# A change to a kernel

A Trainium2 kernel in raw Bass. Each change is traced through the code before it is run; then its result is given, and at the end why.

## The inputs

From the reference program:

~~~python
kernel_name = 'mk_decoder_postln_d1_seqx_r8_d9b96c'
~~~

The reference program's inputs, by name, type and shape:

~~~text
x: float32 [1, 1024, 128]
ctx_1024: float32 [1, 6404, 128]
L0_attn_U: float32 [128, 32]
L0_xattn_Wq: float32 [128, 128]
L0_xattn_bq: float32 [128]
L0_xattn_Wk: float32 [128, 128]
L0_xattn_bk: float32 [128]
L0_xattn_Wv: float32 [128, 128]
L0_xattn_bv: float32 [128]
L0_xattn_Wo: float32 [128, 128]
L0_xattn_bo: float32 [128]
L0_ffn_clip_x: float32 [1]
L0_ffn_clip_down: float32 [1]
L0_ffn_w_gate: float32 [352, 128]
L0_ffn_w_up: float32 [352, 128]
L0_ffn_w_down: float32 [128, 352]
~~~

## The kernel

This version passes the check below. Parts that the changes do not touch are left out, as marked.

~~~python
from contextlib import ExitStack
import concourse.bass as bass
from concourse import mybir
F32 = mybir.dt.float32
BF16 = mybir.dt.bfloat16
I32 = mybir.dt.int32
ALU = mybir.AluOpType
ACT = mybir.ActivationFunctionType
AX = mybir.AxisListType
P = 128
D = 128
R = 32
T = 1024
TQ = T // P
HQ = 512
# ... lines 16 to 18 left out
CT = 3
NC = NT // CT
CK = CT * P
H = 16
# ... lines 23 to 35 stand in the diff
LAST_BPC = LAST_UNITS // BU
BPP = (NC - 1) * BPC + LAST_BPC
BLOCKS = PHASES * BPP
# ... lines 39 to 48 left out
def decoder_layer(nc, x, ctx_in, U, Wq, bq, Wk, bk, Wv, bv, Wo, bo, clip_x, clip_down,
                  w_gate, w_up, w_down, out, score_limit=SCORE_LIMIT):
    stack = ExitStack()
    with stack:
        def sb(name, shape, dt=F32):
            return stack.enter_context(nc.sbuf_tensor(name, shape, dt))
        def sem(name):
            return stack.enter_context(nc.semaphore(name))
        k_parts_dram = nc.dram_tensor("k_parts_dram", [NC, 3, P, CK], BF16, kind="Internal")
        q_parts_dram = nc.dram_tensor("q_parts_dram", [2, 3, P, HQ], BF16, kind="Internal")
        shift_dram = nc.dram_tensor("shift_dram", [2, NG, 3, G, HQ], BF16, kind="Internal")
        ps = stack.enter_context(nc.psum_tensor("ps", [P, 8, 512], F32))
        ACC = [6, 7]
        ident = sb("ident", [P, P])
        ident_bf = sb("ident_bf", [P, P], BF16)
# ... lines 64 to 90 left out
        o_t = sb("o_t", [P, T])
# ... lines 92 to 105 left out
        q_parts = sb("q_parts", [P, 2, 3, HQ], BF16)
        qf = sb("qf", [P, 2, HQ])
        qr = sb("qr", [P, 2, HQ])
        k_abs = sb("k_abs", [P, NC])
        q_abs = sb("q_abs", [P, 2])
        kq_max = sb("kq_max", [P, 3])
# ... lines 112 to 124 stand in the diff
        shift_parts = sb("shift_parts", [16, 3, P], BF16)
        w_gu = sb("w_gu", [P, 2, IT, D])
# ... lines 127 to 150 left out
        x_loaded, u_loaded, w_loaded, ffn_w_loaded = (
            sem("x_loaded"), sem("u_loaded"), sem("w_loaded"), sem("ffn_w_loaded"))
        ctx_loaded = [sem(f"ctx_loaded{i}") for i in range(4)]
        w_turned, wo_loaded, x1_bo_ready = sem("w_turned"), sem("wo_loaded"), sem("x1_bo_ready")
        consts_ready, pe_consts_ready = sem("consts_ready"), sem("pe_consts_ready")
        dve_step, act_step, pool_step = sem("dve_step"), sem("act_step"), sem("pool_step")
        pe_setup, dve_setup, act_setup = sem("pe_setup"), sem("dve_setup"), sem("act_setup")
        dist_done, attn_e_ready, attn_o_done = sem("dist_done"), sem("attn_e_ready"), sem("attn_o_done")
        ctx_turned, ctx_t_ready = sem("ctx_turned"), sem("ctx_t_ready")
        k_projected, v_projected = sem("k_projected"), sem("v_projected")
        kf_ready, k_hi_ready, k_r_ready, k_mid_ready = (
            sem("kf_ready"), sem("k_hi_ready"), sem("k_r_ready"), sem("k_mid_ready"))
        k_parts_ready, v_ready, k_abs_ready = sem("k_parts_ready"), sem("v_ready"), sem("k_abs_ready")
        k_parts_written = [sem(f"k_parts_written{i}") for i in range(4)]
        q_parts_ready, q_parts_written = sem("q_parts_ready"), sem("q_parts_written")
        zero_shift_written, shift_written = sem("zero_shift_written"), sem("shift_written")
        flag_ready = sem("flag_ready")
        k_loaded = [sem(f"k_loaded{i}") for i in range(KS)]
# ... lines 169 to 175 stand in the diff
        pe_tail, dve_tail, act_tail = sem("pe_tail"), sem("dve_tail"), sem("act_tail")
        out_written = sem("out_written")
        class Chain:
            def __init__(self, engine, semaphore):
                self.engine, self.semaphore, self.count = engine, semaphore, 0
            def step(self, instruction):
                self.count += 1
                instruction.then_inc(self.semaphore, 1)
                self.engine.wait_ge(self.semaphore, self.count)
# ... lines 185 to 187 left out
        ctx_rows = ctx_flat[0:(NT - 1) * P, :].rearrange("(p j) d -> p j d", j=NT - 1)
        def row_bc(ap):
# ... lines 190 to 213 stand in the diff
                    n = half * NG + g
                    load_q(sp, 0, half, bass.ds(g * 32, 32), g, g_q_loaded, g_turned, n + 1)
                    with sp.Fori(0, NC) as c:
                        load_k(sp, 1, c, bass.ds(g * 32, 32), g_k_loaded,
                               g_scores_done, n * (NC * G) + c * G + 1)
                    dst = shift_dram[half, g, 0, :, :]
                    offsets = [sp.snap(dst.offset + j * (G * HQ)) for j in range(3)]
# ... lines 221 to 250 left out
        def general_shift_pe(pe):
            pe.sem_inc(g_scores_done, 1)
# ... lines 253 to 265 stand in the diff
                             ).then_inc(g_turned, 1)
        @block.sync
        def _(sp):
# ... lines 269 to 293 left out
            sp.wait_ge(consts_ready, 1)
            sp.dma_start(shift_dram[:].rearrange("a g j k t -> (a g) (j k t)"),
                         bass.AP(zeros_bf[0:8, :].tensor, zeros_bf[0:8, :].offset,
# ... lines 297 to 307 stand in the diff
                    sp.wait_ge(ctx_turned, c0 + (k - 3))
                    load_ctx(c0, k)
# ... lines 310 to 328 left out
            sp.wait_ge(scores_done, AHEAD)
# ... lines 330 to 333 left out
            def all_written():
                for slot in range(4):
                    sp.wait_ge(k_parts_written[slot], 16 * len(range(slot, NC, 4)))
# ... lines 337 to 370 stand in the diff
        @block.gpsimd
        def _(pool):
            chain = Chain(pool, pool_step)
            chain.step(pool.memset(ident[:], 0.0))
            chain.step(pool.affine_select(out=ident[:], in_=ident[:], compare_op=ALU.not_equal,
# ... lines 376 to 383 left out
            pool.memset(n_sel[:, R:R + 1], -0.5)
            pool.memset(y_lhs[R:R + 1, :], 1.0).then_inc(pe_consts_ready, 1)
# ... lines 386 to 394 stand in the diff
                                   ALU.subtract).then_inc(k_parts_ready, 1)
            for k in range(4):
# ... lines 397 to 407 left out
            pool.memset(q_op[:], 0.0).then_inc(consts_ready, 1)
            pool.memset(ones_row[:], 1.0)
            pool.memset(ones_sq[:], 1.0).then_inc(probs_ready, 2)
# ... lines 411 to 417 left out
            pool.wait_ge(dve_setup, V_X1)
            pool.tensor_tensor(
# ... lines 420 to 425 stand in the diff
            act.dma_start(u_sb[:], U).then_inc(u_loaded, 16)
            act.dma_start(wk_sb[:], Wk).then_inc(w_loaded, 16)
# ... lines 428 to 433 left out
            act.activation(y_sq[:], y_rhs[0:R, :], ACT.Square).then_inc(act_setup, 1)
            def turn_ctx(c0, k, first):
# ... lines 436 to 438 left out
                act.activation(ctx_t[:, k % 2, :], ps[:, k % 2, 0:CK], ACT.Copy).then_inc(ctx_t_ready, 1)
# ... lines 440 to 480 left out
            act.activation(o_t[:], ps[:, 4:6, :], ACT.Copy).then_inc(act_setup, 1)
# ... lines 482 to 487 left out
            act.activation(x_t[:], ps[:, 6:8, :], ACT.Copy).then_inc(act_setup, 1)
            prepare(4, 3, False, True)
            for half in range(2):
# ... lines 491 to 493 left out
                act.activation(q_parts[:, half, 0, :], qf[:, half, :], ACT.Copy).then_inc(act_setup, 1)
# ... lines 495 to 504 left out
            with act.Fori(0, BLOCKS // NP) as r:
                for s in range(NP):
# ... lines 507 to 516 stand in the diff
                for j in range(DVE_ROWS, TQ):
                    last = act.activation(target[:, j, :], res[:, j, :], ACT.Identity,
# ... lines 519 to 521 left out
            act.activation(rstd[:], mean_var[:, :, 1], ACT.Sqrt, bias=eps_col[:]).then_inc(act_tail, 1)
            norm(TAIL_NORM2, x2).then_inc(act_tail, 1)
            act.preload_act_table(ACT.Silu)
            act.wait_ge(dve_tail, TAIL_S2)
            act.activation(x2_t[:, HQ:T], ps[:, 1, :], ACT.Identity, scale=act_s[:, 1:2],
                           bias=round_col[:]).then_inc(act_tail, 1)
            for rows, a, b in ISPANS:
                for i in range(a, b):
                    act.wait_ge(pe_tail, TAIL_GU + 2 * i)
                    act.wait_ge(dve_tail, TAIL_XQ)
                    bank = 4 * (i % 2)
                    act.activation(silu[0:rows, i, :], ps[0:rows, bank:bank + 2, :], ACT.Silu,
                                   scale=gu_s[0:rows, 0, i:i + 1]).then_inc(act_tail, 1)
            act.preload_act_table(ACT.Sqrt)
            act.wait_ge(dve_tail, TAIL_S3)
            for rows, i in ((P, 1), (I - 2 * P, 2)):
                act.activation(h_f[0:rows, i, :], h_f[0:rows, i, :], ACT.Identity,
                               scale=act_s[0:rows, 3:4], bias=round_col[0:rows, :]).then_inc(act_tail, 1)
            act.wait_ge(dve_tail, TAIL_VAR3)
            act.activation(rstd[:], mean_var[:, :, 1], ACT.Sqrt, bias=eps_col[:]).then_inc(act_tail, 1)
            norm(TAIL_NORM3, res).then_inc(act_tail, 1)
            act.wait_ge(act_tail, ACT_OUT)
# ... lines 544 to 558 left out
        def _(dve):
# ... lines 560 to 563 left out
            dve.tensor_copy(y_rhs[0:R, :], ps[0:R, 6:8, :].rearrange("p b t -> p (b t)")
                            ).then_inc(dve_setup, 1)
            dve.wait_ge(pe_setup, SETUP_BIAS)
# ... lines 567 to 573 stand in the diff
                dve.tensor_tensor(
                    v_all[:, bass.ds((c0 + k) * CT, CT), :, 0:DH],
                    ps[:, 4 + kk, 0:CK].rearrange("p (j h d) -> p j h d", j=CT, d=DH),
                    bass.AP(bv_bc[:].tensor, bv_bc[:].offset,
                            [list(bv_bc[:].ap[0]), [0, CT], [DH, H], [1, DH]]),
                    ALU.add).then_inc(v_ready, 1)
# ... lines 580 to 661 left out
            def largest():
# ... lines 663 to 665 left out
                dve.tensor_tensor(kq_max[:, 2:3], kq_max[:, 0:1], kq_max[:, 1:2], ALU.mult
                                  ).then_inc(dve_setup, 1)
            split(NC - 1, 0, False, largest)
# ... lines 669 to 675 stand in the diff
                              ).then_inc(flag_ready, 1)
# ... lines 677 to 721 stand in the diff
                chain.step(dve.tensor_tensor(res[:, 4 * b:4 * b + 4, :].rearrange("p j d -> p (j d)"),
                                             ps[:, WO_BANKS[b], :],
                                             x1_bo[:, 4 * b:4 * b + 4, :].rearrange("p j d -> p (j d)"),
# ... lines 725 to 730 stand in the diff
                    wt = ps[:, 5, :].bitcast(BF16)
                    for n in range(2):
# ... lines 733 to 736 left out
            for rows, a, b in ISPANS:
                dve.tensor_copy(w_dn_t[0:rows, a:b, :].rearrange("p a b -> p (a b)"),
                                wt[0:rows, a * P:b * P]).then_inc(dve_tail, 1)
            def norm(std, target):
                dve.wait_ge(act_tail, std)
                chain.step(dve.reciprocal(rstd[:], rstd[:]))
                dve.scalar_tensor_tensor(out=shift[:], in0=mean_var[:, :, 0], scalar=-1.0, in1=rstd[:],
                                         op0=ALU.mult, op1=ALU.mult).then_inc(dve_tail, 1)
# ... lines 745 to 747 left out
            dve.wait_ge(act_tail, ACT_X2)
            def global_scale(column, signal):
                dve.wait_ge(pe_tail, signal)
                dve.tensor_reduce(gmax_row[:, column:column + 1], ps[0:1, 2, 0:P], AX.X, ALU.max
                                  ).then_inc(dve_tail, 1)
                dve.wait_ge(pe_tail, signal + 1)
# ... lines 754 to 767 left out
            dve.wait_ge(act_tail, ACT_XR)
# ... lines 769 to 771 left out
            for rows, a, b in ISPANS:
                for i in range(a, b):
                    dve.wait_ge(pe_tail, TAIL_GU + 2 * i + 1)
                    dve.wait_ge(act_tail, ACT_SILU + i)
                    bank = 4 * (i % 2) + 2
                    dve.scalar_tensor_tensor(
                        out=h_f[0:rows, i, :], in0=ps[0:rows, bank:bank + 2, :].rearrange("p b t -> p (b t)"),
                        scalar=gu_s[0:rows, 1, i:i + 1], in1=silu[0:rows, i, :],
                        op0=ALU.mult, op1=ALU.mult).then_inc(dve_tail, 1)
# ... lines 781 to 789 left out
            for rows, i in ((P, 0), (P, 1), (I - 2 * P, 2)):
                if i:
                    dve.wait_ge(act_tail, ACT_HR + i - 1)
# ... lines 793 to 796 left out
            for b in range(2):
                js = slice(4 * b, 4 * b + 4)
                dve.wait_ge(pe_tail, TAIL_DOWN + b)
# ... lines 800 to 810 left out
        def _(pe):
            pe.wait_ge(pe_consts_ready, 1)
            pe.wait_ge(x_loaded, 16)
            for j in range(TQ):
                last = pe.transpose(ps[:, j // 4, P * (j % 4):P * (j % 4) + P], x_nat[:, j, :], ident[:])
            last.then_inc(pe_setup, 1)
            pe.wait_ge(u_loaded, 16)
            pe.wait_ge(dve_setup, V_XT)
            for b in range(2):
# ... lines 820 to 826 stand in the diff
                if not (first and k < 2):
                    pe.wait_ge(ctx_t_ready, c0 + (k - 1))
                for j in range(CT):
                    last = pe.transpose(ps[:, k % 2, P * j:P * j + P], ctx_nat[:, k % 4, j, :], ident[:])
                last.then_inc(ctx_turned, 1)
            def project(c0, k, first):
                pe.wait_ge(ctx_t_ready, c0 + (k + 1))
                if not (first and k < 2):
                    pe.wait_ge(kf_ready, c0 + (k - 1))
                    pe.wait_ge(v_ready, c0 + (k - 1))
# ... lines 837 to 872 left out
            pe.wait_ge(v_ready, 4)
# ... lines 874 to 899 left out
            for half in range(2):
                pe.matmul(ps[:, 6 + half, :], wq_turned[:], x_t[:, HQ * half:HQ * half + HQ],
                          start=True, stop=True).then_inc(pe_setup, 1)
            with pe.Fori(2, NC // 4) as r:
                for k in range(4):
                    prepare(r * 4, k)
# ... lines 906 to 913 stand in the diff
            for j in range(CT):
                last = pe.transpose(ps[:, 0, P * j:P * j + P], ctx_nat[:, 0, j, :], ident[:])
# ... lines 916 to 919 left out
            pe.transpose(ps[0:1, 1, 0:P], kq_max[:, 2:3], ident[:]).then_inc(pe_setup, 1)
# ... lines 921 to 989 stand in the diff
                    for c in range(2, 2 + KS):
# ... lines 991 to 1017 stand in the diff
                for i in range(a, b):
                    for n in range(2):
                        pe.transpose(wt[:, n * 512 + i * P:n * 512 + i * P + rows],
                                     w_gu_q[0:rows, n, i, :], ident_bf[0:rows, 0:rows])
            wt = ps[:, 3, :].bitcast(BF16)
            for rows, a, b in ISPANS:
                for i in range(a, b):
# ... lines 1025 to 1030 stand in the diff
            for j in range(TQ):
                pe.transpose(ps[:, j // 4, P * (j % 4):P * (j % 4) + P], x2[:, j, :], ident[:])
            def spread_max(column, at, first):
                pe.wait_ge(dve_tail, at)
                pe.transpose(ps[0:1, 2, 0:P], gmax[:, column:column + 1], ident[:]).then_inc(pe_tail, 1)
                pe.wait_ge(dve_tail, at + 1)
                pe.matmul(ps[:, 2, P:P + 1], ones_row[:], gmax_row[:, first:first + 1], start=True,
                          stop=True).then_inc(pe_tail, 1)
            spread_max(0, TAIL_GM2, 0)
            pe.wait_ge(dve_tail, TAIL_XQ)
            for rows, a, b in ISPANS:
                for i in range(a, b):
                    if i >= 2:
                        pe.wait_ge(dve_tail, TAIL_GU_FREE + i - 1)
                    for n in range(2):
# ... lines 1046 to 1049 left out
                        last.then_inc(pe_tail, 1)
            spread_max(4, TAIL_GM3, 1)
            pe.wait_ge(dve_tail, TAIL_HQ + IT - 1)
            for j in range(TQ):
# ... lines 1054 to 1058 left out
                if j % 4 == 3:
                    last.then_inc(pe_tail, 1)
W_LOADS = 16 * 6
FFN_LOADS = 16 * 7
# ... lines 1063 to 1077 stand in the diff
def kernel(**inputs):
    import numpy as _np
# ... lines 1080 to 1093 left out
~~~

## The check

Each version is built for the chip and then run in the instruction-level simulator with its race detector on. The run must end, and the outputs must be finite and agree with the reference within bounds. A version can fail by a data race, a semaphore race, a deadlock, NaN or inf, wrong values, a read of memory that it has not written, or a refusal by the build. The simulator fills memory that was never written with NaN and refuses most reads of bytes that still belong to an earlier tile. The race detector takes semaphore waits and drains, with what follows from them, as order. Queue order serves between TensorE's matmuls and transposes, except in the row-tile case below; on another engine it does not order a compute instruction's write after an earlier compute instruction's read, whatever the distance. It also counts as data races, when nothing orders them, two engines on one PSUM bank and 32-partition quadrant, reads included; two matmuls from different row tiles of one tiling mode into one bank and quadrant; and two Pool instructions in which different Q7 cores both read or both write the same 16 partitions, the cores being counted from each operand's start partition. A wait on an engine's compute instruction covers its earlier compute instructions. Most reads of SBUF or PSUM bytes last written under another tensor's name are refused, padding included.

## Change 1, to the kernel above

~~~diff
--- before.py
+++ after.py
@@ -23,13 +23,19 @@
 DH = D // H
 G = 4
 NG = H // G
-KR = 96
+R2 = 2
+G2 = G // R2
+KR = 59
+W2 = P // R2
+K_LOAD = 16 * 3 * R2
+Q_LOAD = 16 * 4 * R2
 BU = 3
 KS = 4
 BPC = CT * G // BU
 NP = 8
 VPC = 4
 AHEAD = 5
+V_AHEAD = 2 * VPC
 DVE_ROWS = 5
 PHASES = NG * (T // HQ)
 LAST_UNITS = (CT - 1) * G + 1
@@ -112,13 +118,17 @@
         bound = sb("bound", [1, D])
         flag = sb("flag", [1, 1], I32)
         v_all = sb("v_all", [P, NT, H, DH + 1])
-        k_op = sb("k_op", [P, KS, G, CK], BF16)
-        q_op = sb("q_op", [P, 2, G, HQ], BF16)
+        k_op = sb("k_op", [P, KS, G2, CK], BF16)
+        q_op = sb("q_op", [P, 2, G2, HQ], BF16)
         v_op = sb("v_op", [P, 2, CT, G * (DH + 1)])
         probs = sb("probs", [P, NP, BU, 512])
         acc_sb = sb("acc_sb", [P, HQ])
-        att_rden = sb("att_rden", [P, 4, G])
-        att = sb("att", [P, 4, PHASES + 1, G, DH])
+        acc_t = sb("acc_t", [P, HQ // R, R])
+        att_rden = sb("att_rden", [P, HQ // R])
+        att_t = sb("att_t", [P, HQ // R, R])
+        att_rows = sb("att_rows", [P, HQ])
+        last_rden = sb("last_rden", [P, 4, G])
+        last_att = sb("last_att", [P, 4, G, DH])
         row_max = sb("row_max", [P, 4, G])
         chunk_max = sb("chunk_max", [P, 4, G])
         shift_f = sb("shift_f", [16, 2, P])
@@ -169,7 +179,8 @@
         q_loaded = [sem("q_loaded0"), sem("q_loaded1")]
         v_staged = sem("v_staged")
         scores_done, probs_ready, values_done = sem("scores_done"), sem("probs_ready"), sem("values_done")
-        acc_copied, acc_turned, acc_free = sem("acc_copied"), sem("acc_turned"), sem("acc_free")
+        acc_free, acc_step = sem("acc_free"), sem("acc_step")
+        att_ready, o_written = sem("att_ready"), sem("o_written")
         g_k_loaded, g_q_loaded = sem("g_k_loaded"), sem("g_q_loaded")
         g_scores_done, g_max_taken = sem("g_scores_done"), sem("g_max_taken")
         g_turned, g_shift_step = sem("g_turned"), sem("g_shift_step")
@@ -190,24 +201,34 @@
             v = ap.rearrange("(a n) -> a n", a=1)
             return bass.AP(v.tensor, v.offset, [[0, P], [1, ap.shape[0]]])
         block = stack.enter_context(nc.Block())
-        def load_k(sp, slot, chunk, group, signal, counter, count):
-            src = k_parts_dram[chunk, 0, group, :].rearrange("(d k) t -> d (k t)", k=G)
-            offsets = [sp.snap(src.offset + a * (P * CK)) for a in range(3)]
-            sp.wait_ge(counter, count)
-            for a in range(3):
-                sp.dma_start(k_op[32 * a:32 * a + 24, slot, :, :].rearrange("p k t -> p (k t)"),
-                             bass.AP(src.tensor, offsets[a], [[0, 3]] + [list(v) for v in src.ap])
-                             ).then_inc(signal, 16)
-        def load_q(sp, slot, half, group_rows, group, signal, counter=None, count=None):
-            src = q_parts_dram[half, 0, group_rows, :].rearrange("(d k) t -> d (k t)", k=G)
-            src = bass.AP(src.tensor, sp.snap(src.offset), [[P * HQ, 3]] + [list(v) for v in src.ap])
+        def load_k(sp, slot, chunk, group, signal, counter=None, count=None):
+            src = k_parts_dram[chunk, 0, group, :]
+            rows = P // (NG * R2)
+            starts = [sp.snap(src.offset + r * (rows * CK)) for r in range(R2)]
             if counter is not None:
                 sp.wait_ge(counter, count)
-            for a in range(3):
-                sp.dma_start(q_op[32 * a:32 * a + 24, slot, :, :].rearrange("p k t -> p (k t)"),
-                             src).then_inc(signal, 16)
-            sp.dma_start(q_op[24:27, slot, :, :].rearrange("p k t -> p (k t)"),
-                         shift_dram[half, group].rearrange("j k t -> j (k t)")).then_inc(signal, 16)
+            for r in range(R2):
+                for a, b, parts in ((0, 24, 3), (24, 40, 2), (40, 56, 2)):
+                    sp.dma_start(k_op[W2 * r + a:W2 * r + b, slot, :, :].rearrange("p i t -> p (i t)"),
+                                 bass.AP(src.tensor, starts[r],
+                                         [[P * CK, parts], [G2 * CK, DH], [1, G2 * CK]])
+                                 ).then_inc(signal, 16)
+        def load_q(sp, slot, half, group_rows, group, signal, counter=None, count=None):
+            src = q_parts_dram[half, 0, group_rows, :]
+            rows = P // (NG * R2)
+            starts = [[sp.snap(src.offset + n * (P * HQ) + r * (rows * HQ)) for r in range(R2)]
+                      for n in range(3)]
+            if counter is not None:
+                sp.wait_ge(counter, count)
+            for r in range(R2):
+                for n, (a, b, copies) in enumerate(((0, 24, 3), (24, 40, 2), (40, 56, 2))):
+                    sp.dma_start(q_op[W2 * r + a:W2 * r + b, slot, :, :].rearrange("p i t -> p (i t)"),
+                                 bass.AP(src.tensor, starts[n][r],
+                                         [[0, copies], [G2 * HQ, DH], [1, G2 * HQ]])
+                                 ).then_inc(signal, 16)
+                sp.dma_start(q_op[W2 * r + 56:W2 * r + 59, slot, :, :].rearrange("p i t -> p (i t)"),
+                             shift_dram[half, group, :, G2 * r:G2 * r + G2, :].rearrange("j i t -> j (i t)")
+                             ).then_inc(signal, 16)
         def general_shift_sp(sp):
             with sp.Fori(0, 2) as half:
                 with sp.Fori(0, NG) as g:
@@ -253,13 +274,14 @@
             pe.sem_inc(g_turned, 1)
             with pe.Fori(0, 2 * NG) as n:
                 with pe.Fori(0, NC) as c:
-                    pe.wait_ge(g_q_loaded, 64 * n + 64)
-                    pe.wait_ge(g_k_loaded, n * (48 * NC) + c * 48 + 48)
+                    pe.wait_ge(g_q_loaded, n * Q_LOAD + Q_LOAD)
+                    pe.wait_ge(g_k_loaded, n * (K_LOAD * NC) + c * K_LOAD + K_LOAD)
                     for k in range(G):
+                        a, i = W2 * (k // G2), k % G2
                         pe.wait_ge(g_max_taken, n * (2 * NC * G + 1) + c * (2 * G) + (2 * k + 1))
                         for j in range(4):
-                            last = pe.matmul(ps[:, j, 0:CK], q_op[0:KR, 0, k, P * j:P * j + P],
-                                             k_op[0:KR, 1, k, :], start=True, stop=True)
+                            last = pe.matmul(ps[:, j, 0:CK], q_op[a:a + KR, 0, i, P * j:P * j + P],
+                                             k_op[a:a + KR, 1, i, :], start=True, stop=True)
                         last.then_inc(g_scores_done, 1)
                 pe.wait_ge(g_max_taken, n * (2 * NC * G + 1) + (2 * NC * G + 1))
                 pe.transpose(ps[0:16, 4, 0:P], row_max[:].rearrange("p j k -> p (j k)"), ident[:]
@@ -297,11 +319,7 @@
                                  [list(zeros_bf[0:8, :].ap[0]), [0, 3 * G], [1, HQ]])
                          ).then_inc(zero_shift_written, 16)
             sp.wait_ge(k_parts_written[0], 16)
-            for a in range(3):
-                src = k_parts_dram[0, a, 0:32, :].rearrange("(d k) t -> d (k t)", k=G)
-                sp.dma_start(k_op[32 * a:32 * a + 24, 0, :, :].rearrange("p k t -> p (k t)"),
-                             bass.AP(src.tensor, src.offset, [[0, 3]] + [list(v) for v in src.ap])
-                             ).then_inc(k_loaded[0], 16)
+            load_k(sp, 0, 0, slice(0, 32), k_loaded[0])
             with sp.Fori(2, NC // 4) as r:
                 c0 = r * 4
                 for k in range(4):
@@ -337,34 +355,35 @@
             sp.wait_ge(flag_ready, 1)
             with sp.If(sp.value_load(flag[0:1, 0:1]) > 0):
                 all_written()
-                sp.wait_ge(k_loaded[1], 48)
+                sp.wait_ge(k_loaded[1], K_LOAD)
                 general_shift_sp(sp)
                 sp.wait_ge(shift_written, 48 * 2 * NG)
                 load_q(sp, 0, 0, slice(0, 32), 0, g_q_loaded, g_turned, 2 * NG + 1)
                 load_k(sp, 1, 1, slice(0, 32), g_k_loaded, g_scores_done, 2 * NG * NC * G + 1)
             all_written()
-            with sp.Fori(0, 2) as half:
-                for ph in range(NG):
-                    f0 = half * (NG * BPP) + ph * BPP
-                    def load(slot, before, chunk, group):
-                        load_k(sp, slot, chunk, slice(32 * group, 32 * group + 32), k_loaded[slot],
-                               scores_done, before + AHEAD)
-                    def next_phase(group):
-                        for k in range(KS):
-                            done = BPP if k == KS - 1 else (NC - KS + k + 1) * BPC
-                            load((ph + 1 + k) % KS, f0 + done, k, group)
-                    with sp.Fori(0, NC // KS - 1) as r:
-                        for k in range(KS):
-                            load((ph + k) % KS, f0 + r * (KS * BPC) + (k + 1) * BPC, r * KS + (k + KS), ph)
-                    load(ph % KS, f0 + (NC - KS) * BPC, NC - 1, ph)
-                    if ph < NG - 1:
-                        load_q(sp, 1 - ph % 2, half, slice(32 * ph + 32, 32 * ph + 64), ph + 1,
-                               q_loaded[1 - ph % 2])
-                        next_phase(ph + 1)
-                    else:
-                        with sp.If(half < 1):
-                            load_q(sp, 1 - ph % 2, 1, slice(0, 32), 0, q_loaded[1 - ph % 2])
-                            next_phase(0)
+            for ph in range(PHASES):
+                half, g = divmod(ph, NG)
+                f0 = ph * BPP
+                def load(slot, before, chunk, group):
+                    load_k(sp, slot, chunk, slice(32 * group, 32 * group + 32), k_loaded[slot],
+                           scores_done, before + AHEAD)
+                with sp.Fori(0, NC // KS - 1) as r:
+                    for k in range(KS):
+                        load((ph + k) % KS, f0 + r * (KS * BPC) + (k + 1) * BPC, r * KS + (k + KS), g)
+                load(ph % KS, f0 + (NC - KS) * BPC, NC - 1, g)
+                if ph < PHASES - 1:
+                    after = (g + 1) % NG
+                    load_q(sp, 1 - ph % 2, (ph + 1) // NG, slice(32 * after, 32 * after + 32), after,
+                           q_loaded[1 - ph % 2])
+                    for k in range(KS):
+                        done = BPP if k == KS - 1 else (NC - KS + k + 1) * BPC
+                        load((ph + 1 + k) % KS, f0 + done, k, after)
+                if ph:
+                    half, g = divmod(ph - 1, NG)
+                    sp.wait_ge(att_ready, ph)
+                    for k in range(G):
+                        sp.dma_start(o_t[32 * g + DH * k:32 * g + DH * k + DH, HQ * half:HQ * half + HQ],
+                                     att_rows[32 * k:32 * k + DH, :]).then_inc(o_written, 16)
             sp.wait_ge(dve_tail, TAIL_OUT)
             sp.dma_start(out_rows[:, 0:DVE_ROWS, :], res[:, 0:DVE_ROWS, :]).then_inc(out_written, 16)
             sp.wait_ge(out_written, 32)
@@ -386,9 +405,11 @@
             pool.wait_ge(pe_consts_ready, 1)
             for w, turned in ((wk_sb, wk_turned), (wq_sb, wq_turned), (bias_rows, bias_turned)):
                 pool.wait_ge(w_loaded, W_LOADS)
-                pool.tensor_copy(turned[:].rearrange("p (g d k) -> p g d k", g=NG, k=G),
-                                 w[:].rearrange("p (g k d) -> p g d k", g=NG, k=G)
-                                 ).then_inc(w_turned, 1)
+                for r in range(R2):
+                    pool.tensor_copy(
+                        turned[:].rearrange("p (g r d i) -> p g r d i", g=NG, r=R2, i=G2)[:, :, r],
+                        w[:].rearrange("p (g i r d) -> p g r d i", g=NG, r=R2, i=G2)[:, :, r]
+                        ).then_inc(w_turned, 1)
             def third_part(c0, k):
                 pool.wait_ge(k_mid_ready, c0 + (k + 1))
                 pool.tensor_tensor(k_parts[:, k % 4, 2, :], kr[:, k % 4, :], k_parts[:, k % 4, 1, :],
@@ -420,6 +441,18 @@
                 x1_bo[:], x1[:],
                 bass.AP(bo_bc[:].tensor, bo_bc[:].offset, [list(bo_bc[:].ap[0]), [0, TQ], [1, D]]),
                 ALU.add).then_inc(x1_bo_ready, 1)
+            def stage(slot, m, tile, head):
+                pool.wait_ge(v_ready, NC + 1)
+                pool.wait_ge(values_done, m * VPC + VPC)
+                pool.tensor_copy(
+                    v_op[:, slot].rearrange("p j (h d) -> p j h d", h=G),
+                    v_all[:, bass.ds(tile, CT), head:head + G, :]).then_inc(v_staged, 1)
+            for ph in range(PHASES):
+                m, head = ph * NC, ph % NG * G
+                stage(m % 2, m, 0, head)
+                with pool.Fori(0, NC // 2) as r:
+                    stage((m + 1) % 2, m + r * 2 + 1, r * (2 * CT) + CT, head)
+                    stage(m % 2, m + r * 2 + 2, r * (2 * CT) + 2 * CT, head)
         @block.scalar
         def _(act):
             chain = Chain(act, act_step)
@@ -507,10 +540,9 @@
                     act.wait_ge(scores_done, r * NP + (s + 1 + AHEAD))
                     act.activation(probs[:, s], ps[:, 3 * (s % 2):3 * (s % 2) + 3, :], ACT.Exp,
                                    scale=SCALE).then_inc(probs_ready, 1)
-            for half in range(2):
-                act.wait_ge(pe_tail, TAIL_ATT_T[half])
-                act.activation(o_t[:, HQ * half:HQ * half + HQ], ps[:, half, :], ACT.Copy
-                               ).then_inc(act_tail, 1)
+            act.wait_ge(pe_tail, TAIL_ATT_T)
+            act.activation(o_t[32 * (NG - 1):P, HQ:T], ps[32 * (NG - 1):P, 1, :], ACT.Copy
+                           ).then_inc(act_tail, 1)
             act.preload_act_table(ACT.Sqrt)
             def norm(signal, target):
                 act.wait_ge(dve_tail, signal)
@@ -567,7 +599,6 @@
             dve.tensor_copy(bias_cols[:], ps[:, 5, 0:2]).then_inc(dve_setup, 1)
             dve.tensor_copy(y_lhs[0:R, :], ps[0:R, 6:8, :].rearrange("p b t -> p (b t)")
                             ).then_inc(dve_setup, 1)
-            dve.memset(att_rden[:], 1.0).then_inc(acc_free, 1)
             def split(c0, k, first, between=None):
                 kk = k % 2
                 dve.wait_ge(v_projected, c0 + (k + 1))
@@ -669,7 +700,7 @@
             dve.wait_ge(v_ready, NC)
             dve.wait_ge(pe_setup, SETUP_BOUND)
             chain.step(dve.tensor_reduce(bound[:, 0:H],
-                                         ps[0:1, 1, 0:D].rearrange("p (g d k) -> p g k d", d=DH, k=G),
+                                         ps[0:1, 1, 0:D].rearrange("p (x d i) -> p x i d", d=DH, i=G2),
                                          AX.X, ALU.add))
             chain.step(dve.tensor_reduce(bound[:, H:H + 1], bound[:, 0:H], AX.X, ALU.max))
             dve.tensor_scalar(flag[:], bound[:, H:H + 1], score_limit / SCALE, None, ALU.is_gt
@@ -677,45 +708,28 @@
             dve.wait_ge(flag_ready, 1)
             with dve.If(dve.value_load(flag[0:1, 0:1]) > 0):
                 general_shift_dve(dve)
-            def stage(slot, m, tile, head):
-                dve.wait_ge(values_done, m * VPC + 1)
-                dve.tensor_copy(
-                    v_op[:, slot].rearrange("p j (h d) -> p j h d", h=G),
-                    v_all[:, bass.ds(tile, CT), head:head + G, :]).then_inc(v_staged, 1)
-            def copy_acc(parity, m):
-                dve.wait_ge(values_done, m * VPC + (VPC + 1))
-                dve.tensor_copy(acc_sb[:], ps[:, ACC[parity], :]).then_inc(acc_copied, 1)
-            def divide_acc(slot, parity, count):
-                dve.wait_ge(acc_turned, count)
-                turned = ps[:, ACC[parity], :].rearrange("p (j k d) -> p j k d", j=4, k=G)
-                dve.reciprocal(att_rden[:], turned[:, :, :, DH]).then_inc(acc_copied, 1)
-                dve.wait_ge(acc_copied, 2 * count)
-                rden = att_rden[:].rearrange("p j k -> p (j k)")
-                dve.tensor_tensor(
-                    att[:, :, bass.ds(slot, 1)].rearrange("p j o k d -> p j (o k) d"),
-                    turned[:, :, :, 0:DH],
-                    bass.AP(rden.tensor, rden.offset, [list(rden.ap[0]), [G, 4], [1, G], [0, DH]]),
-                    ALU.mult).then_inc(acc_free, 1)
             dve.tensor_tensor(v_all[:, NT - 1].rearrange("p (g k) d -> p g k d", k=G),
                               v_all[:, NT - 1].rearrange("p (g k) d -> p g k d", k=G),
                               bass.AP(last_rows[:].tensor, last_rows[:].offset,
                                       [list(last_rows[:].ap[0]), [0, NG], [1, G], [0, DH + 1]]),
                               ALU.mult).then_inc(v_ready, 1)
-            dve.wait_ge(v_ready, NC + 1)
-            with dve.Fori(0, 2) as half:
-                for ph in range(NG):
-                    m = half * (NG * NC) + ph * NC
-                    even, head = ph % 2, ph * G
-                    stage(even, m, 0, head)
-                    copy_acc(1 - even, m)
-                    stage(1 - even, m + 1, CT, head)
-                    divide_acc(half * NG + ph, 1 - even, half * NG + (ph + 1))
-                    with dve.Fori(1, NC // 2) as r:
-                        stage(even, m + r * 2, r * (2 * CT), head)
-                        stage(1 - even, m + r * 2 + 1, r * (2 * CT) + CT, head)
-                    stage(even, m + (NC - 1), (NC - 1) * CT, head)
-            copy_acc(1, PHASES * NC)
-            divide_acc(PHASES, 1, PHASES + 1)
+            def add_acc(ph):
+                dve.wait_ge(values_done, V_AHEAD + VPC * NC * (ph + 1))
+                acc_chain.step(dve.tensor_copy(acc_sb[:], ps[:, ACC[0], :]))
+                acc_chain.step(dve.tensor_tensor(acc_sb[:], acc_sb[:], ps[:, ACC[1], :], ALU.add))
+            acc_chain = Chain(dve, acc_step)
+            for ph in range(PHASES - 1):
+                add_acc(ph)
+                acc_chain.step(dve.transpose(acc_t[:].rearrange("p n d -> p (n d)"), acc_sb[:]))
+                dve.sem_inc(acc_free, 1)
+                acc_chain.step(dve.reciprocal(att_rden[:], acc_t[:, :, DH]))
+                acc_chain.step(dve.tensor_tensor(
+                    att_t[:, :, 0:DH], acc_t[:, :, 0:DH],
+                    bass.AP(att_rden[:].tensor, att_rden[:].offset,
+                            [list(att_rden[:].ap[0]), [1, HQ // R], [0, DH]]), ALU.mult))
+                if ph:
+                    dve.wait_ge(o_written, 16 * G * ph)
+                dve.transpose(att_rows[:], att_t[:].rearrange("p n d -> p (n d)")).then_inc(att_ready, 1)
             dve.wait_ge(x1_bo_ready, 1)
             for b in range(2):
                 dve.wait_ge(pe_tail, TAIL_WO[b])
@@ -725,6 +739,15 @@
                                              ALU.add))
                 last = spread(dve, range(4 * b, 4 * b + 4))
                 if b == 0:
+                    add_acc(PHASES - 1)
+                    dve.wait_ge(pe_tail, TAIL_ACC_T)
+                    turned = ps[:, 0, :].rearrange("p (j k d) -> p j k d", j=4, k=G)
+                    acc_chain.step(dve.reciprocal(last_rden[:], turned[:, :, :, DH]))
+                    rden = last_rden[:].rearrange("p j k -> p (j k)")
+                    dve.tensor_tensor(
+                        last_att[:], turned[:, :, :, 0:DH],
+                        bass.AP(rden.tensor, rden.offset, [list(rden.ap[0]), [G, 4], [1, G], [0, DH]]),
+                        ALU.mult).then_inc(att_ready, 1)
                     dve.wait_ge(pe_tail, TAIL_DN_BC)
                     dve.tensor_copy(dn_bc[:], ps[:, 4, 0:D]).then_inc(dve_tail, 1)
                     dve.wait_ge(pe_tail, TAIL_W_T)
@@ -820,7 +843,7 @@
                 last = pe.matmul(ps[0:R, 6 + b, :], u_sb[:], x_t[:, HQ * b:HQ * b + HQ],
                                  start=True, stop=True)
             last.then_inc(pe_setup, 1)
-            pe.wait_ge(w_turned, 3)
+            pe.wait_ge(w_turned, 3 * R2)
             pe.transpose(ps[:, 5, 0:2], bias_turned[:], ident[0:2, 0:2]).then_inc(pe_setup, 1)
             def turn(c0, k, first):
                 pe.wait_ge(ctx_loaded[k % 4], c0 * 4 + 16)
@@ -906,8 +929,8 @@
             pe.wait_ge(act_setup, ACT_Q + 1)
             pe.wait_ge(consts_ready, 1)
             pe.matmul(ps[:, ACC[0], :], zeros_bf[:, 0:P], zeros_bf[:], start=True, stop=True
-                      ).then_inc(values_done, VPC + 1)
-            pe.matmul(ps[:, ACC[1], :], ident_bf[:], k_op[:, 1].rearrange("p k t -> p (k t)")[:, 0:HQ],
+                      ).then_inc(values_done, V_AHEAD)
+            pe.matmul(ps[:, ACC[1], :], ident_bf[:], k_op[:, 1].rearrange("p i t -> p (i t)")[:, 0:HQ],
                       start=True, stop=True).then_inc(scores_done, AHEAD)
             pe.wait_ge(ctx_loaded[0], 16 * (NC // 4) + 32)
             pe.wait_ge(ctx_t_ready, NC - 2)
@@ -921,69 +944,78 @@
             pe.wait_ge(flag_ready, 1)
             with pe.If(pe.value_load(flag[0:1, 0:1]) > 0):
                 general_shift_pe(pe)
-                pe.wait_ge(g_q_loaded, 64 * (2 * NG + 1))
-                pe.wait_ge(g_k_loaded, 48 * (2 * NG * NC + 1))
+                pe.wait_ge(g_q_loaded, Q_LOAD * (2 * NG + 1))
+                pe.wait_ge(g_k_loaded, K_LOAD * (2 * NG * NC + 1))
             pe.wait_ge(v_ready, NC)
             pe.wait_ge(kf_ready, NC)
+            def score(kslot, q, bank, j, k, a):
+                i, r = divmod(k, R2)
+                return pe.matmul(ps[a:a + P // G, bank, :],
+                                 k_op[W2 * r:W2 * r + KR, kslot, i, P * j + a:P * j + a + P // G],
+                                 q_op[W2 * r:W2 * r + KR, q, i, :], start=True, stop=True,
+                                 skip_group_check=True)
             def scores(kslot, q, ph, last_chunk, s):
-                for u in range(BU):
-                    bank = BU * ((ph * BPP + s) % 2) + u
+                banks = [BU * ((ph * BPP + s) % 2) + u for u in range(BU)]
+                packed = last_chunk and s == LAST_BPC - 1
+                if packed:
+                    for k in range(0, G, R2):
+                        score(kslot, q, banks[BU - 1], CT - 1, k, P // G * k)
+                for u in range(BU - packed):
                     j, k = divmod(s * BU + u, G)
-                    if last_chunk and j == CT - 1:
-                        for k in range(G):
-                            a = P // G * k
-                            last = pe.matmul(ps[a:a + P // G, bank, :],
-                                             k_op[0:KR, kslot, k, P * j + a:P * j + a + P // G],
-                                             q_op[0:KR, q, k, :], start=True, stop=True,
-                                             skip_group_check=True)
-                    else:
-                        last = pe.matmul(ps[:, bank, :], k_op[0:KR, kslot, k, P * j:P * j + P],
-                                         q_op[0:KR, q, k, :], start=True, stop=True)
+                    for a in range(0, P, P // G):
+                        last = score(kslot, q, banks[u], j, k, a)
+                if packed:
+                    for k in range(1, G, R2):
+                        last = score(kslot, q, banks[BU - 1], CT - 1, k, P // G * k)
                 last.then_inc(scores_done, 1)
-            def values(slot, ph, first_block, j, last_chunk, first=False, a=0, b=HQ):
+            def values(slot, first_block, j, last_chunk, count=1, first=False, a=0, b=HQ):
+                packed = last_chunk and j == CT - 1
                 for k in range(G):
-                    block, u = divmod(j * G + (0 if last_chunk and j == CT - 1 else k), BU)
-                    last = pe.matmul(ps[32 * k:32 * k + DH + 1, ACC[ph % 2], a:b],
-                                     v_op[:, slot, j, (DH + 1) * k:(DH + 1) * (k + 1)],
-                                     probs[:, (first_block + block) % NP, u, a:b], start=first,
-                                     stop=True, skip_group_check=True)
-                last.then_inc(values_done, 2 if last_chunk and j == CT - 1 else 1)
+                    block, u = divmod(j * G + (0 if packed else k), BU)
+                    for h in range(R2):
+                        if packed and h != k // G2:
+                            continue
+                        last = pe.matmul(ps[32 * k:32 * k + DH + 1, ACC[h], a:b],
+                                         v_op[W2 * h:W2 * h + W2, slot, j, (DH + 1) * k:(DH + 1) * (k + 1)],
+                                         probs[W2 * h:W2 * h + W2, (first_block + block) % NP, u, a:b],
+                                         start=first, stop=True, skip_group_check=True)
+                last.then_inc(values_done, count)
             def chunk(ph, c, i=None, reach=0):
                 m = ph * NC + c
-                slot, q = m % 2, ph % 2
+                q = ph % 2
                 f = ph * BPP + c * BPC
                 def at(count, step):
-                    return count if i is None else i * (reach * step) + count
+                    return count if i is None else pe.to_reg(i * (reach * step) + count)
+                def wait(signal, count):
+                    if i is not None:
+                        pe.wait_ge(consts_ready, 1)
+                    pe.wait_ge(signal, count)
                 for s in range(LAST_BPC if c == NC - 1 else BPC):
-                    pe.wait_ge(probs_ready, at(f + s + 1, BPC))
+                    wait(probs_ready, at(f + s + 1, BPC))
                     scores(m % KS, q, ph, c == NC - 1, s)
                     if s == 2 and m + 1 < PHASES * NC:
-                        pe.wait_ge(k_loaded[(m + 1) % KS], at(48 * ((m + 1) // KS + 1), 48 // KS))
-                    if s == (2 if c == NC - 1 else 3):
-                        pe.wait_ge(v_staged, at(m + 1, 1))
-                    if s == 3:
-                        if c == 0:
-                            pe.wait_ge(acc_free, ph + 1)
-                        values(slot, ph, f, 0, False, first=c == 0)
-                    elif c == 0 and ph == 0:
-                        pass
-                    elif c == 0:
-                        values(1 - slot, ph - 1, f - LAST_BPC, s, True)
-                    elif s == 1:
-                        values(1 - slot, ph, f - BPC, 2, False)
+                        wait(k_loaded[(m + 1) % KS], at(K_LOAD * ((m + 1) // KS + 1), K_LOAD // KS))
+                    if m == 0:
+                        continue
+                    if s == 0:
+                        wait(v_staged, at(m, 1))
+                    slot = 1 - m % 2
+                    if c == 0:
+                        if s < CT:
+                            values(slot, f - LAST_BPC, s, True, count=2 if s == 1 else 1)
+                    elif c == NC - 1:
+                        values(slot, f - BPC, s, False, count=2 if s == 1 else 1)
+                    elif s == 0:
+                        if c == 1 and ph:
+                            pe.wait_ge(acc_free, ph)
+                        values(slot, f - BPC, 0, False, first=c == 1)
+                    elif s == 3:
+                        values(slot, f - BPC, 2, False)
                     else:
-                        values(1 - slot, ph, f - BPC, 1, False, a=s * (HQ // 4), b=(s + 2) * (HQ // 4))
-                    if c == 1 and s == 2:
-                        turn_acc(1 - q, ph + 1)
-            def turn_acc(parity, count):
-                pe.wait_ge(acc_copied, 2 * count - 1)
-                for j in range(4):
-                    last = pe.transpose(ps[:, ACC[parity], P * j:P * j + P], acc_sb[:, P * j:P * j + P],
-                                        ident[:])
-                last.then_inc(acc_turned, 1)
-            pe.wait_ge(k_loaded[0], 48)
+                        values(slot, f - BPC, 1, False, a=(s - 1) * (HQ // 2), b=s * (HQ // 2))
+            pe.wait_ge(k_loaded[0], K_LOAD)
             for ph in range(PHASES):
-                pe.wait_ge(q_loaded[ph % 2], 64 * (ph // 2 + 1))
+                pe.wait_ge(q_loaded[ph % 2], Q_LOAD * (ph // 2 + 1))
                 chunk(ph, 0)
                 chunk(ph, 1)
                 with pe.Fori(0, (NC - 5) // KS) as i:
@@ -991,27 +1023,23 @@
                         chunk(ph, c, i, KS)
                 for c in range(NC - 3, NC):
                     chunk(ph, c)
-            for j in range(CT):
-                pe.wait_ge(probs_ready, BLOCKS + min(j + 1, 2))
-                values((PHASES * NC - 1) % 2, PHASES - 1, BLOCKS - LAST_BPC, j, True)
-            def turn_att(half):
-                for st in range(4):
-                    last = pe.transpose(ps[:, half, P * st:P * st + P],
-                                        att[:, st, 1 + 4 * half:5 + 4 * half].rearrange(
-                                            "p g k d -> p (g k d)"), ident[:])
-                last.then_inc(pe_tail, 1)
             def project_out(half):
-                pe.wait_ge(act_tail, half + 1)
                 for st in range(4):
                     j = 4 * half + st
                     last = pe.matmul(ps[:, WO_BANKS[half], P * st:P * st + P],
                                      o_t[:, P * j:P * j + P], wo_sb[:], start=True, stop=True)
                 last.then_inc(pe_tail, 1)
-            turn_att(0)
-            turn_acc(1, PHASES + 1)
+            pe.wait_ge(o_written, 16 * G * NG)
+            pe.wait_ge(probs_ready, BLOCKS + 1)
             project_out(0)
-            pe.wait_ge(acc_free, PHASES + 2)
-            turn_att(1)
+            pe.wait_ge(v_staged, PHASES * NC)
+            for j in range(CT):
+                pe.wait_ge(probs_ready, BLOCKS + min(j + 1, 2))
+                values((PHASES * NC - 1) % 2, BLOCKS - LAST_BPC, j, True, count=2 if j == 1 else 1)
+            pe.wait_ge(acc_step, LAST_ACC)
+            for j in range(4):
+                last = pe.transpose(ps[:, 0, P * j:P * j + P], acc_sb[:, P * j:P * j + P], ident[:])
+            last.then_inc(pe_tail, 1)
             pe.matmul(ps[:, 4, 0:D], ones_sq[:], dn_diag[:], start=True, stop=True).then_inc(pe_tail, 1)
             wt = ps[:, 5, :].bitcast(BF16)
             for rows, a, b in ISPANS:
@@ -1025,6 +1053,14 @@
                     last = pe.transpose(wt[0:rows, i * P:i * P + P], w_dn_q[:, i * P:i * P + rows],
                                         ident_bf[:])
             last.then_inc(pe_tail, 1)
+            pe.wait_ge(att_ready, PHASES)
+            for st in range(4):
+                last = pe.matmul(ps[32 * (NG - 1):P, 1, P * st:P * st + P],
+                                 last_att[:, st].rearrange("p k d -> p (k d)"), ident[:],
+                                 start=True, stop=True)
+            last.then_inc(pe_tail, 1)
+            pe.wait_ge(act_tail, 1)
+            pe.wait_ge(o_written, 16 * G * (PHASES - 1))
             project_out(1)
             pe.wait_ge(dve_tail, TAIL_X2)
             pe.wait_ge(act_tail, ACT_X2)
@@ -1063,15 +1099,16 @@
 SETUP_XT, SETUP_YT, SETUP_BIAS, SETUP_NROW, SETUP_NCOL, SETUP_OT, SETUP_X1T = 1, 2, 3, 4, 5, 6, 7
 SETUP_Q = 8
 SETUP_BOUND = 10
+LAST_ACC = 5 * (PHASES - 1) + 2
 V_XT, V_Y, V_BIAS, V_YL, V_NROW, V_NORMS, V_RES, V_VAR, V_X1, V_KQ = 1, 2, 3, 4, 5, 6, 7, 8, 9, 10
 ACT_SIG, ACT_OT, ACT_STD1, ACT_X1T, ACT_Q = 2, 3, 4, 5, 6
-TAIL_ATT_T, TAIL_WO = (1, 3), (2, 6)
-TAIL_DN_BC, TAIL_W_T, TAIL_MAX2, TAIL_GU, TAIL_MAX3, TAIL_DOWN = 4, 5, 7, 9, 15, 17
-WO_BANKS = [6, 2]
+TAIL_WO, TAIL_ACC_T, TAIL_ATT_T = (1, 6), 2, 5
+TAIL_DN_BC, TAIL_W_T, TAIL_MAX2, TAIL_GU, TAIL_MAX3, TAIL_DOWN = 3, 4, 7, 9, 15, 17
+WO_BANKS = [2, 6]
 TAIL_VAR2, TAIL_NORM2, TAIL_X2, TAIL_GM2, TAIL_S2, TAIL_XQ = 4, 7, 8, 9, 11, 12
 TAIL_GU_FREE = 12
 TAIL_GM3, TAIL_S3, TAIL_HQ, TAIL_VAR3, TAIL_NORM3, TAIL_OUT = 16, 18, 19, 22, 23, 24
-ACT_STD2, ACT_X2, ACT_XR, ACT_SILU, ACT_HR, ACT_STD3, ACT_OUT = 3, 4, 5, 6, 9, 11, 12
+ACT_STD2, ACT_X2, ACT_XR, ACT_SILU, ACT_HR, ACT_STD3, ACT_OUT = 2, 3, 4, 5, 8, 10, 11
 _INS = ['x', 'ctx_1024', 'L0_attn_U', 'L0_xattn_Wq', 'L0_xattn_bq', 'L0_xattn_Wk', 'L0_xattn_bk',
         'L0_xattn_Wv', 'L0_xattn_bv', 'L0_xattn_Wo', 'L0_xattn_bo', 'L0_ffn_clip_x',
         'L0_ffn_clip_down', 'L0_ffn_w_gate', 'L0_ffn_w_up', 'L0_ffn_w_down']
~~~

### Trace

1. Hunks in order.
- Constants: R2=2, G2=2, KR=59, W2=64, K_LOAD=96, Q_LOAD=128, V_AHEAD=8. With H=16, DH=8, NG=4, PHASES=8, BPC=4, LAST_UNITS=9, LAST_BPC=3.
- Buffers: `k_op`, `q_op` third dim G to G2; new `acc_t`, `att_t` [128,16,32], `att_rows`, `last_rden`, `last_att`.
- Semaphores: `acc_step`, `att_ready`, `o_written` replace `acc_copied`, `acc_turned`.
- `load_k`/`load_q`: two row halves at partitions 0 and 64, 6 and 8 DMAs.
- `general_shift_pe`: operands from partition `a` = 0 or 64.
- SP: first load through `load_k`; phases unrolled; DMAs `att_rows` to `o_t`.
- Pool: permutation in two copies, `w_turned` to 6; `stage` moves here.
- ACT: one copy, bank 1 partitions 96:128.
- DVE: memset of `att_rden` and the wait `v_ready >= NC + 1` removed; `add_acc`, two transposes per phase; last phase in the tail.
- PE: `score`, `scores`, `values`, `chunk` rewritten with row tiles 0 and 64; tail reordered.
- Tail constants; `WO_BANKS = [2, 6]`.

2. Loads. Each half fills rows 0:24, 24:40, 40:56 of `k_op` and 0:59 of `q_op`. Source counts: 3×8×(2·384) into 24 partitions × 768, matching; 2×8 into 16. Six DMAs × 16 = 96 = K_LOAD, eight × 16 = 128 = Q_LOAD. The score matmul reads `k_op[W2*r:W2*r+59]`, so rows 56:59 and 120:123 are read but never loaded; they pair with the shift rows of `q_op`. The initialisation of `k_op` is in lines left out (near `pool.memset(q_op[:], 0.0)`). The first `q_loaded` load and the k loads for slots 1..3 are also left out.

3. Part pairing: the k rows hold parts (0,1,2), (0,1), (0,1) against q parts 0,0,0 / 1,1 / 2,2. Only the k2·q1 and k2·q2 products drop, which are tiny terms. Pool layout `(g r d i)` from `(g i r d)` gives head k = 2i + r, and `score` uses `i, r = divmod(k, R2)`, consistent. The `If` branch indexes `a, i = W2*(k//G2), k%G2`, the same slot order as `shift_dram[..., G2*r:G2*r+G2]`.

4. Do the score matmuls put two row tiles into one bank and quadrant? An ordinary block: `banks[u]` gets `divmod(s*BU+u, G)`, one head per bank, four matmuls a = 0,32,64,96, all from row tile r = k % 2. Within a block there is no clash.

5. Bank reuse across blocks. Block 0 (banks 0,1,2) holds units 0,1,2, r = 0,1,0. Block 2 (same banks) holds units 6,7,8, k = 2,3,0, r = 0,1,0. Block 1 has units 3,4,5, r = 1,0,1 and block 3 has units 9,10,11, r = 1,0,1. At phase boundaries the parity shifts. In every case `wait(probs_ready, f+s+1)`, with the initial 2 from `ones_sq`, means that Exp of block f+s-2 has finished. That Exp waited on `scores_done`, so reuse is ordered by semaphores.

6. The packed block: c = NC-1, s = 2. First `for k in range(0, G, R2)` writes k=0 to partitions 0:32 and k=2 to 64:96 of `banks[2]`, both with r=0. Then units 6,7 go to `banks[0]`, `banks[1]`. Last, k=1 writes 32:64 and k=3 writes 96:128 of `banks[2]`, with r=1. The bank is shared across row tiles, but the quadrants are 0,2 against 1,3. The check counts a race only for the same bank and quadrant, so the disjoint output partitions close this. Each `start=True` clears bits only on its own quadrant, as the Trainium skill page "PSUM — Partial Sum Buffer" states for the zero region.

7. `values`: row tile h writes `ACC[h]`, so h=0 always goes to bank 6 and h=1 to bank 7. No bank sees both tiles. In the packed case head k's probabilities sit in partitions 32k:32k+32, in half k//2, and `h != k // G2` is skipped. The other head in that half is handled by `last_rows`, as V is masked per head. First write: `first=c == 1`, j=0, full width, each quadrant of each bank gets its own start.

8. Are the probabilities ready? At step s of chunk c the wait covers blocks up to f+s-2. The previous chunk's blocks are f-4..f-1. At s=0, j=0 has units 0..3 in blocks f-4, f-3, covered. At s=1,2, j=1 has units 4..7 in f-3, f-2, covered. At s=3, j=2 needs f-1, covered. For c=NC-1 (s=0,1,2 → j=s), j=2 needs f-1 at s=2, where f is covered. For c=0 the blocks are f-3..f-1: j=0 needs f-2 at s=0, j=1 needs f-1 at s=1, both exact.

9. `values_done`: 8 initially, 4 per chunk in each branch (1+2+1 or 1+1+1+1). `stage(m)` waits 4m+4 = 8 + 4(m-1), so chunk m-2, the last reader of the slot, is done. PE waits `v_staged >= m` at s=0 of chunk m for chunk m-1, which needs only values of m-3, so no cycle. The double increments skip 4m+10 only, never a multiple of 4. `add_acc` waits 8 + 4·NC·(ph+1), the end of the phase. The removed `v_ready >= NC+1` wait reappears in `stage`.

10. Accumulator reuse: `dve.sem_inc(acc_free, 1)` follows `acc_chain.step(dve.transpose(...))`, whose wait has confirmed both PSUM reads. PE waits `acc_free >= ph` before `first=True`. LAST_ACC = 5·7 + 2 = 37: five steps per phase (copy, add, transpose, reciprocal, multiply), then two. `acc_sb` is fully written from banks 6 and 7. Bank 6 was zeroed, and bank 7 holds finite `k_op` content in the rows `values` never names (32k+9..32k+31).

11. Who writes `att_t` before it is read? The only write is `att_t[:, :, 0:DH]`, columns 0:8 of each group of 32. The next instruction is `dve.transpose(att_rows[:], att_t[:].rearrange("p n d -> p (n d)"))`, which reads all 512 columns. Columns 8:32 of every group, 24×16 = 384 per partition, have no writer. `att_t` is a name new in this change, so unchanged lines cannot initialise it, and no hunk holds a memset of it. The transpose only moves those bytes to rows 32k+8..32k+31 of `att_rows`, and the DMA takes `att_rows[32*k:32*k+DH]` only, so the output would not be touched. The read itself is still of unwritten SBUF, in phase 0, on every schedule.

12. Remaining places. `att_rows` reuse waits `o_written >= 64·ph`, and SP waits `att_ready >= ph` before each group of four DMAs. The next group cannot be issued until DVE has passed that wait, so the counts are unambiguous. `project_out(0)` waits `o_written >= 256`; phase 4's group depends on DVE having seen 256 already. Tail `pe_tail` order: WO 1, ACC_T 2, DN_BC 3, W_T 4, ATT_T 5, WO 6, matching the constants. Bank 2 is free at `probs_ready >= BLOCKS+1`, since the last block (odd index) uses banks 3..5. The write to bank 4 follows the `BLOCKS+2` wait.

13. Weighing. The cross-row-tile matmuls stay apart by bank or quadrant, or by a semaphore wait where a bank is reused, and the semaphore counts agree. The unseen `k_op` initialisation cannot be judged. The certain finding is the transpose reading unwritten columns of `att_t` at the end of phase 0. The forecast is a failure there as a read of unwritten memory; NaN on the way is the second possibility, and a pass would need the simulator to tolerate that read.

Verdict before the run: it reads memory that it has not written, or goes out of bounds (chance of passing: 24 in 100).

### Result

The version read memory that it had not written, or went out of bounds.

~~~text
RuntimeError: Attempt to read data for sbuf tensor att_t (id: 66) accessed memory that's partially uninitialized
~~~

## Trying a fix

Step 11 found this fault: the partly uninitialised `att_t` in the message is its 384 columns read by the transpose into `att_rows`. A repair that keeps `att_t` as the transpose's input has to give all 512 columns a writer. One `memset` before the phase loop suffices, and `LAST_ACC` must count its step.

~~~diff
--- before.py
+++ after.py
@@ -719,4 +719,5 @@
                 acc_chain.step(dve.tensor_tensor(acc_sb[:], acc_sb[:], ps[:, ACC[1], :], ALU.add))
             acc_chain = Chain(dve, acc_step)
+            acc_chain.step(dve.memset(att_t[:], 0.0))
             for ph in range(PHASES - 1):
                 add_acc(ph)
@@ -1100,5 +1101,5 @@
 SETUP_Q = 8
 SETUP_BOUND = 10
-LAST_ACC = 5 * (PHASES - 1) + 2
+LAST_ACC = 5 * (PHASES - 1) + 3
 V_XT, V_Y, V_BIAS, V_YL, V_NROW, V_NORMS, V_RES, V_VAR, V_X1, V_KQ = 1, 2, 3, 4, 5, 6, 7, 8, 9, 10
 ACT_SIG, ACT_OT, ACT_STD1, ACT_X1T, ACT_Q = 2, 3, 4, 5, 6
~~~

The `memset` writes all of `att_t`, and its chain wait orders it before the phase 0 multiply. Later multiplies touch only columns 0:8, so the zeros stay. The new risk is the count: the last accumulator add now raises `acc_step` to 38, which the new `LAST_ACC` matches, and step 39 waits for PE's transposes. A fault hidden in later phases or in the reordered tail is the remaining risk; a pass is likelier. Chance of passing: 77 in 100.

The patched version passed the check.

The run confirms that the `memset` into `att_t` with the new `LAST_ACC` passes the check (the patched version was not run on a chip). All 512 columns now have a writer before the transpose. The `memset` only quiets the check: the columns that it fills are discarded after the transpose, so the rows that the DMA takes hold the same values with or without it. It gives up no part of the change; DVE gains one instruction and one wait ahead of phase 0. Widening the multiply from `DH` to `R` columns would also write `att_t` in full. No run tested the two hunks apart.

## Why change 1 failed

The rule is the check's: it refuses most reads of unwritten memory, this block transpose's included, whether or not the value is used later. Before the change, `divide_acc` filled whole slots of `att`, all `G` heads by `DH` columns, and `turn_att` read only slots that it had filled, so no padding was read.

Only the checker objects: the Trainium skill page "VectorE: DVE Perf Modes" states that this transpose works in independent 32×32 blocks, so the stale columns stay out of the rows that the DMA takes.

The trace in hindsight. Step 11 decided it: it asked who writes a name that is new in the change, and compared the written columns with the columns read.

Left-out lines carried these points, among others: the initialisation of `k_op` rows 56:59 and 120:123 (step 2, left open), the masking by `last_rows` (step 7) and "finite `k_op` content" in bank 7 (step 10). The patched version keeps those lines, the row-tile matmuls and the dropped k2·q1 and k2·q2 products. Of the semaphore counts it alters only `LAST_ACC`, by the one step that the `memset` adds. The check accepts them; that settles nothing for the chip. The message settles step 13's doubt: the read is refused before any NaN is reported.

To carry over. When a change adds a tensor that is written through a slice and then read whole, as by the block transpose here, compare the elements written with the elements read; the simulator refused the read although the extra columns were discarded afterwards.
